# Schedule of the last groups' routing inside expert 0's early tiles: when PE ranks group 6 and how many top-2 steps DVE takes per hidden block

A Trainium2 kernel in raw Bass, reviewed for correctness before it was run.

## The reference

~~~python
import numpy as np
import jax
import jax.numpy as jnp
def _softmax(x, axis=-1):
    return jax.nn.softmax(x, axis=axis)
def _gelu(x):
    return jax.nn.gelu(x, approximate=True)
def _silu(x):
    return jax.nn.silu(x)
def _sigmoid(x):
    return jax.nn.sigmoid(x)
def _layernorm(x, axis=-1, eps=1e-05):
    m = jnp.mean(x, axis=axis, keepdims=True)
    v = jnp.var(x, axis=axis, keepdims=True)
    return (x - m) / jnp.sqrt(v + eps)
def _scatter_add(tgt, idx, src, axis=0):
    return tgt.at[idx].add(src)
def _segment_sum(src, seg, n):
    return jax.ops.segment_sum(src, seg, n)
kernel_name = 'mk_adaln_d1_jaxref_r4_f00bca'
def setup_inputs(seed: int=0):
    np.random.seed(seed)
    _w = jnp.asarray
    def _L0_attn_setup():
        import jax, jax.numpy as jnp
        import numpy as np
        EPS = 1e-08
        def _combine(c1, c2):
            a1, b1 = c1
            a2, b2 = c2
            return (a1 * a2, a2 * b1 + b2)
        key = jax.random.key(seed)
        ks = jax.random.split(key, 5)
        B, S, D = (4, 512, 256)
        H = 2 * D
        x = jax.random.normal(ks[0], (B, S, D), dtype=jnp.float32)
        rms_scale = jnp.ones((D,), dtype=jnp.float32)
        split_scale = jax.random.uniform(ks[1], (D,), dtype=jnp.float32)
        W_K = jax.random.normal(ks[2], (D, H), dtype=jnp.float32) * D ** (-0.5)
        W_ugg = jax.random.normal(ks[3], (D, 3 * H), dtype=jnp.float32) * D ** (-0.5)
        W_out = jax.random.normal(ks[4], (H, D), dtype=jnp.float32) * H ** (-0.5)
        return {'x': x, 'rms_scale': rms_scale, 'split_scale': split_scale, 'W_K': W_K, 'W_ugg': W_ugg, 'W_out': W_out}
    _L0_attn_in = _L0_attn_setup()
    def _L0_ffn_setup():
        import jax, jax.numpy as jnp
        import numpy as np
        N_EMBED = 256
        FFN_HIDDEN = 1024
        NUM_EXPERTS = 8
        TOP_K = 2
        key = jax.random.key(seed)
        ks = jax.random.split(key, 8)
        d, f, E = (N_EMBED, FFN_HIDDEN, NUM_EXPERTS)
        s_d = 1.0 / np.sqrt(d)
        s_f = 1.0 / np.sqrt(f)
        return {'x': jax.random.normal(ks[0], (2, 512, d), dtype=jnp.float32), 'Wg': jax.random.uniform(ks[1], (d, E), jnp.float32, -s_d, s_d), 'bg': jax.random.uniform(ks[2], (E,), jnp.float32, -s_d, s_d), 'W1': jax.random.uniform(ks[3], (E, d, f), jnp.float32, -s_d, s_d), 'b1': jax.random.uniform(ks[4], (E, f), jnp.float32, -s_d, s_d), 'W2': jax.random.uniform(ks[5], (E, f, d), jnp.float32, -s_f, s_f), 'b2': jax.random.uniform(ks[6], (E, d), jnp.float32, -s_f, s_f)}
    _L0_ffn_in = _L0_ffn_setup()
    _L0_c = _w((lambda *s: np.random.randn(*s).astype(np.float32) * 0.05)(4, 256))
    _L0_wmod = _w((lambda *s: np.random.randn(*s).astype(np.float32) * 0.05)(256, 6 * 256) * 256 ** (-0.5))
    _d = {'L0_attn_x': _L0_attn_in['x'], 'L0_attn_rms_scale': _L0_attn_in['rms_scale'], 'L0_attn_split_scale': _L0_attn_in['split_scale'], 'L0_attn_W_K': _L0_attn_in['W_K'], 'L0_attn_W_ugg': _L0_attn_in['W_ugg'], 'L0_attn_W_out': _L0_attn_in['W_out'], 'L0_ffn_Wg': _L0_ffn_in['Wg'], 'L0_ffn_bg': _L0_ffn_in['bg'], 'L0_ffn_W1': _L0_ffn_in['W1'], 'L0_ffn_b1': _L0_ffn_in['b1'], 'L0_ffn_W2': _L0_ffn_in['W2'], 'L0_ffn_b2': _L0_ffn_in['b2'], 'L0_c': _L0_c, 'L0_wmod': _L0_wmod}
    _x0 = _d['L0_attn_x']
    _d['L0_attn_x'] = jax.random.normal(jax.random.fold_in(jax.random.key(seed), 1), (4, 1024, 256), dtype=_x0.dtype)
    del _x0
    return _d
def reference(L0_attn_x, L0_attn_rms_scale, L0_attn_split_scale, L0_attn_W_K, L0_attn_W_ugg, L0_attn_W_out, L0_ffn_Wg, L0_ffn_bg, L0_ffn_W1, L0_ffn_b1, L0_ffn_W2, L0_ffn_b2, L0_c, L0_wmod):
    def _L0_attn_ref(x, rms_scale, split_scale, W_K, W_ugg, W_out):
        import jax, jax.numpy as jnp
        import numpy as np
        EPS = 1e-08
        def _combine(c1, c2):
            a1, b1 = c1
            a2, b2 = c2
            return (a1 * a2, a2 * b1 + b2)
        B, S, D = x.shape
        residual = x
        norm = jnp.linalg.norm(x, axis=-1, keepdims=True) * D ** (-0.5)
        xn = rms_scale * x / (norm + EPS) * split_scale
        K = jax.nn.sigmoid(xn @ W_K)
        u, g_in, g_out = jnp.split(xn @ W_ugg, 3, axis=-1)
        u = u * jax.nn.sigmoid(g_in) * (1.0 - K)
        g_out = jax.nn.sigmoid(g_out)
        Kshift = jnp.concatenate([jnp.zeros_like(K[:, :1]), K[:, :-1]], axis=1)
        _, outputs = jax.lax.associative_scan(_combine, (Kshift, u), axis=1)
        y = outputs * g_out @ W_out
        return y + residual
    def _L0_ffn_ref(x, Wg, bg, W1, b1, W2, b2):
        import jax, jax.numpy as jnp
        import numpy as np
        N_EMBED = 256
        FFN_HIDDEN = 1024
        NUM_EXPERTS = 8
        TOP_K = 2
        gate_scores = jax.nn.softmax(x @ Wg + bg, axis=-1)
        topk_scores, topk_idx = jax.lax.top_k(gate_scores, TOP_K)
        topk_scores = topk_scores / (jnp.sum(topk_scores, axis=-1, keepdims=True) + 1e-08)
        onehot = jax.nn.one_hot(topk_idx, NUM_EXPERTS, dtype=x.dtype)
        combine_w = jnp.einsum('bsk,bske->bse', topk_scores, onehot)
        output = jnp.zeros_like(x)
        for e in range(NUM_EXPERTS):
            h = jax.nn.gelu(x @ W1[e] + b1[e])
            y = h @ W2[e] + b2[e]
            output = output + y * combine_w[..., e:e + 1]
        return output
    x = L0_attn_x
    mod = (_silu(L0_c) @ L0_wmod).reshape(L0_c.shape[0], 6, 1, -1)
    sa, ca, ga, sb, cb, gb = (mod[:, 0], mod[:, 1], mod[:, 2], mod[:, 3], mod[:, 4], mod[:, 5])
    ga = (2 * (ga >= 0) - 1) * jnp.maximum(jnp.abs(ga), 0.25)
    gb = (2 * (gb >= 0) - 1) * jnp.maximum(jnp.abs(gb), 0.25)
    h = _layernorm(x, axis=-1) * (1 + ca) + sa
    x = x + ga * _L0_attn_ref(h, L0_attn_rms_scale, L0_attn_split_scale, L0_attn_W_K, L0_attn_W_ugg, L0_attn_W_out)
    h = _layernorm(x, axis=-1) * (1 + cb) + sb
    x = x + gb * _L0_ffn_ref(h, L0_ffn_Wg, L0_ffn_bg, L0_ffn_W1, L0_ffn_b1, L0_ffn_W2, L0_ffn_b2)
    return x
_drawn_inputs = setup_inputs
def setup_inputs(seed=0):
    import zlib
    import numpy as np
    out = dict(_drawn_inputs(seed))
    spreads = {'L0_attn_rms_scale': (1.0, 0.6)}
    factors = {'L0_attn_split_scale': 4.433,
     'L0_attn_W_K': 8.0,
     'L0_ffn_bg': 8.0,
     'L0_ffn_b1': 25.42,
     'L0_ffn_b2': 8.0}
    for name, (base, spread) in spreads.items():
        noise = np.random.default_rng([zlib.crc32(name.encode()), seed]).standard_normal(out[name].shape)
        drawn = base * np.exp(spread * noise) if base else spread * noise
        out[name] = jnp.asarray(drawn.astype(out[name].dtype))
    for name, factor in factors.items():
        out[name] = (out[name] * factor).astype(out[name].dtype)
    return out
~~~

## The kernel before

This version deadlocked:

~~~text
DeadlockException: Deadlock detected!
simulate(): machine quiescent with 11 timeline(s) still parked — deadlock:
  core 0 I-11243: parked on SemWait { wait: SyncWait { sync_type: semaphore, id: 200, ant_name: Some("s_gelu_done"), wait_mode: sem_ge_reg, wait_value: None, wait_reg: Some("DVE_dve_gelu_done") }, receive_overhead_ns: 7 }
  core 0 I-11245: parked on DeviceAcquire { device: Engine { engine: DVE, component: WAIT_STAGE }, role: OTHER, parts: DeviceParts { mask: 65535, mode: 0 } }
  core 0 I-11247: parked on DeviceAcquire { device: Engine { engine: DVE, component: WAIT_STAGE }, role: OTHER, parts: DeviceParts { mask: 65535, mode: 0 } }
  core 0 I-11249: parked on DeviceAcquire { device: Engine { engine: DVE, component: WAIT_STAGE }, role: OTHER, parts: DeviceParts { mask: 65535, mode: 0 } }
  core 0 I-11251: parked on DeviceAcquire { device: Engine { engine: DVE, component: WAIT_STAGE }, role: OTHER, parts: DeviceParts { mask: 65535, mode: 0 } }
  core 0 I-11252: parked on DeviceAcquire { device: Engine { engine: DVE, component: WAIT_STAGE }, role: OTHER, parts: DeviceParts { mask: 65535, mode: 0 } }
  core 0 I-11253: parked on DeviceAcquire { device: Engine { engine: DVE, component: WAIT_STAGE }, role: OTHER, parts: DeviceParts { mask: 65535, mode: 0 } }
  core 0 I-1429: parked on SemWait { wait: SyncWait { sync_type: semaphore, id: 204, ant_name: Some("s_y_ready"), wait_mode: sem_ge_reg, wait_value: None, wait_reg: Some("Pool_pool_y_ready") }, receive_overhead_ns: 8 }
[cut]
~~~

Parts that the change does not touch are left out, as marked.

~~~python
from contextlib import ExitStack
import concourse.bass as bass
from concourse import mybir
F32 = mybir.dt.float32
F32R = mybir.dt.float32r
BF16 = mybir.dt.bfloat16
I32 = mybir.dt.int32
ALU = mybir.AluOpType
ACT = mybir.ActivationFunctionType
AX = mybir.AxisListType.X
D = 256
H = 512
E = 8
FF = 1024
NF = FF // 128
T = 512
TE = 256
MW = 8
DW = D + MW
NG = 8
NB = 4
TOK = NG * T
CAP = TOK
MAGIC = 0x5F3759DF
THIRD = 3.0 / 8
SENT_6 = 16 * 8 * 2
SENT_8 = 16 * 8 * 4
EARLY = 3
KINDS = (("k_ready", 0), ("in_gated", 2), ("scanned", 1), ("o_gated", 3))
X_LOADED = ("x_loaded0", "x_loaded1", "x_loaded2")
SEMAPHORES = (
# ... lines 32 to 46 left out
def build(nc, x, rms, split, W_K, W_ugg, W_out, Wg, bg, W1, b1, W2, b2, c, wmod, out):
    x_rows = x.rearrange("b s d -> (b s) d")
    out_rows = out.rearrange("b s d -> (b s) d")
    Xd = nc.dram_tensor("disp_x", (E * CAP + E * 256, DW), F32, kind="Internal").ap()
    Xm = Xd.rearrange("r (q c) -> (r q) c", c=MW)
    modd = nc.dram_tensor("mod_rows", (NB, 6 * D), F32, kind="Internal").ap()
    def rows(t, g):
        return t[g * T:(g + 1) * T, :].rearrange("(j p) d -> p j d", p=128)
    with ExitStack() as ctx:
        def sb(stack, name, shape, dt=F32):
            return stack.enter_context(nc.sbuf_tensor(name, shape, dt))
# ... lines 58 to 108 left out
        tp = [ctx.enter_context(nc.psum_tensor(f"tp{i}", [128, 512], F32)) for i in range(2)]
        mm = [ctx.enter_context(nc.psum_tensor(f"mm{i}", [128, 512], F32)) for i in range(4)]
        yb = [ctx.enter_context(nc.psum_tensor(f"yb{i}", [128, 512], F32)) for i in range(2)]
        with ExitStack() as p1:
            WH = sb(p1, "WH", [128, 2, 2048], F32R)
            WL = sb(p1, "WL", [128, 2, 2048], F32R)
# ... lines 115 to 129 left out
        with ExitStack() as p2:
            SH = [None, None]
            SL = [None, None]
# ... lines 133 to 166 left out
        S = {name: ctx.enter_context(nc.semaphore("s_" + name)) for name in SEMAPHORES}
# ... lines 168 to 198 left out
        def split_high(e, n, q):
# ... lines 200 to 202 left out
            done = S["split_high1" if q < 4 else "split_high2"]
            if q < 4 and n > 1:
                e.tensor_copy(SH[n % 2][:, r], wraw[n % 2][:, r]).then_inc(done, 1)
            else:
# ... lines 207 to 247 left out
        def sp_program(e):
# ... lines 249 to 321 left out
            for n in range(E):
# ... lines 323 to 343 left out
                def tile(nth, parts):
                    if n == 0 and nth is None:
                        wait_for_groups()
                    load(rows_of)
# ... lines 348 to 373 left out
        def pool_program(e):
# ... lines 375 to 465 left out
            for g in range(NG):
# ... lines 467 to 481 left out
                if g >= 1:
                    ln2_modulate(g - 1)
                if g % 2 == 1 and g + 1 < NG:
                    gate_wout(g // 2 + 1)
                if g == 2:
# ... lines 487 to 555 left out
        def act_program(e):
# ... lines 557 to 701 left out
            def routing(nth, f):
                if nth == 0 and f == 6:
                    ln2_scale(NG - 1)
                if nth == 1 and f in (4, 5):
                    h2t_copy_last(f - 4)
                if nth == 2 and f == 2:
                    gate_sigmoid(NG - 2)
            for n in range(E):
                def tile(nth, parts):
                    c_ = slice(0, 128 * parts)
                    for f in range(NF):
# ... lines 713 to 716 left out
                        e.activation(mm[f % 4][:, c_], mm[f % 4][:, c_], ACT.Gelu_apprx_tanh, bias=bias)\
                            .then_inc(S["gelu_done"], 1)
                        if n == 0 and nth is not None:
                            if nth < 2 and f in (1, 2, 3, 7):
                                split_high(e, 1, 4 * nth + f % 4)
                            routing(nth, f)
                        if n and nth == 0 and n + 1 < E and f >= 4:
                            split_high(e, n + 1, f)
                    part()
# ... lines 726 to 731 left out
        def pe_program(e):
            rl, due = counter(e, "pe", ("hidden_low", "y_taken", "rows_loaded", "rows_low"))
            def main_part(g, hc, part):
# ... lines 735 to 740 left out
                for q in range(2 * part, 2 * part + 2):
# ... lines 742 to 744 left out
                    for k in range(2):
                        for t, (a, b) in enumerate(((WH, xh), (WH, xl), (WL, xh))):
                            i = e.matmul(mm[q][:, :], a[:, k, c0:c0 + 128], b[:, g % 2, k, :],
                                         start=(k == 0 and t == 0), stop=(k == 1 and t == 2))
                    i.then_inc(S["main_done"], 1)
            def main(g, hc):
                main_part(g, hc, 0)
                main_part(g, hc, 1)
            def turn_xn(g):
                e.wait_ge(S["xn_ready"], g + 1)
                e.wait_ge(S["vec_copied"], 1)
                past(e, "xn_low", 2 * g)
                past(e, "ranks_read", g - 2)
                for k in range(2):
                    for j in range(4):
                        i = e.transpose(tp[k][:, j * 128:(j + 1) * 128], xnb[:, j, k * 128:(k + 1) * 128], ident[:, :])
                    i.then_inc(S["xn_turned"], 1)
            def project(g, hc):
                n = 4 * g + hc
                e.wait_ge(S["o_gated"], n + 1)
                e.wait_ge(S["wout_gated"], g // 2 + 1)
                if hc == 0:
                    past(e, "x2_ready", g)
                for j in range(4):
                    i = e.matmul(yb[j // 2][:, (j % 2) * D:(j % 2 + 1) * D], og[:, n % 2, j * 128:(j + 1) * 128],
                                 wog[:, (g // 2) % 2, hc, :], start=(hc == 0 and j % 2 == 0), stop=(hc == 3),
                                 skip_group_check=True)
                i.then_inc(S["projected"], 1)
            def turn_h2(g):
                e.wait_ge(S["h2_ready"], g + 1)
                e.wait_ge(S["xn_low"], 2 * min(g + 3, NG))
                past(e, "ranks_read", g)
                if g == NG - 2:
                    e.wait_ge(S["early_read"], 1)
                for k in range(2):
                    for j in range(4):
                        i = e.transpose(tp[k][:, j * 128:(j + 1) * 128],
                                        h2all[:, 4 * g + j, k * 128:(k + 1) * 128], ident[:, :])
                    i.then_inc(S["h2_turned"], 1)
            def turn_h2_last(half):
                g = NG - 1
                e.wait_ge(S["h2_ready"], NG)
                e.wait_ge(S["ranks_read"], NG - 1)
                if half:
                    e.wait_ge(S["h2t_copied"], 2 * g + 1)
                for k in range(2):
                    for j in range(2):
                        i = e.transpose(yb[1][:, (2 * k + j) * 128:(2 * k + j + 1) * 128],
                                        h2all[:, 4 * g + 2 * half + j, k * 128:(k + 1) * 128], ident[:, :])
                i.then_inc(S["h2_turned"], 1)
            def logits(g):
                e.wait_ge(S["h2t_copied"], 2 * g + 2)
                e.wait_ge(S["gate_loaded"], 32)
                if g == NG - 2:
                    e.wait_ge(S["x2_ready"], NG)
                o = at_logits(g)
                for j in range(4):
                    for k in range(2):
                        i = e.matmul(o[:, j * E:(j + 1) * E], h2T[:, k, j * 128:(j + 1) * 128], wg[:, k, :],
                                     start=(k == 0), stop=(k == 1))
                i.then_inc(S["logits_done"], 1)
            def rank(g):
                e.wait_ge(S["chosen"], g + 1)
                past(e, "counted", g)
                e.wait_ge(S["const_made"], 7)
                flat = selb[:, :, :].rearrange("p j e -> p (j e)")
                o = at_places(g)
                e.matmul(o, upper[:, :], flat, start=True, stop=False, skip_group_check=True)
                for q in range(1, 4):
                    e.matmul(o[:, E * q:4 * E], ones[:, :], flat[:, 0:E * (4 - q)], start=False, stop=False,
                             skip_group_check=True)
                e.matmul(o, ones[:, :], bc(csum[:, :], 4), start=False, stop=True,
                         skip_group_check=True).then_inc(S["ranked"], 1)
            e.wait_ge(S["const_made"], 6)
            e.wait_ge(S["vec_loaded"], 64)
            e.transpose(tp[0][:, 0:76], vrow[:, :], ident[0:76, 0:76]).then_inc(S["vec_turned"], 1)
            e.wait_ge(S["c_silu"], 1)
            e.wait_ge(S["wmod_loaded"], 16)
            for to, c0 in ((mm[3], D), (yb[0], 0)):
                for k in range(2):
                    i = e.matmul(to[:, 0:D], scT[:, k, 0:1].to_broadcast([128, 128]), wmod_sb[:, k, c0:c0 + D],
                                 start=(k == 0), stop=(k == 1))
                i.then_inc(S["mod_made"], 1)
            for n in range(3):
                if n == 1:
                    e.wait_ge(S["wmod2_loaded"], 16)
                for k in range(2):
                    i = e.matmul(mm[n][0:NB, :], scT[:, k, :], wmod_sb[:, k, n * 512:(n + 1) * 512],
                                 start=(k == 0), stop=(k == 1))
                i.then_inc(S["mod_made"], 1)
            turn_xn(0)
            for g in range(NG):
                last = g == NG - 1
                main_part(g, 0, 0)
                if g >= 2:
                    turn_h2(g - 2)
                main_part(g, 0, 1)
                if g >= 1:
                    project(g - 1, 3)
                if g >= 2:
                    logits(g - 2)
                main(g, 1)
                project(g, 0)
                if g >= 2:
                    rank(g - 2)
                main(g, 2)
                project(g, 1)
                main_part(g, 3, 0)
                if not last:
                    turn_xn(g + 1)
                else:
                    e.wait_ge(S["counted"], NG - 2)
                    e.matmul(early_totals, ones[:, :], csum[:, :], start=True, stop=True).then_inc(S["early_counted"], 1)
                main_part(g, 3, 1)
                if last:
                    turn_h2(g - 1)
                project(g, 2)
            project(NG - 1, 3)
            def count_all():
                for j in range(4):
                    e.matmul(totals, ones[:, :], selb[:, j, :], start=(j == 0), stop=False)
                e.matmul(totals, ones[:, :], csum[:, :], start=False, stop=True).then_inc(S["total_counted"], 1)
            def routing(nth, f):
                if nth == 0 and f == 3:
                    logits(NG - 2)
                if nth == 0 and f == 5:
                    rank(NG - 2)
                if nth == 1 and f in (4, 5):
                    turn_h2_last(f - 4)
                if nth == 1 and f == 7:
                    logits(NG - 1)
                if nth == 2 and f == 4:
                    rank(NG - 1)
                    count_all()
            def turn():
                due("rows_loaded", 32)
                for k in range(2):
                    for j in range(2):
                        i = e.transpose(tp[k][:, j * 128:(j + 1) * 128], xin[:, j, k * 128:(k + 1) * 128], ident[:, :])
                    i.then_inc(S["rows_turned"], 1)
            e.sem_inc(S["layer2_done"], NF)
            e.wait_ge(S["h2t_copied"], 2 * NG - 2)
            turn()
            ks = []
            for n in range(E):
                s = n % 2
                w1h, w1l = (t[s][:, 0:2048].rearrange("p (c n) -> p c n", c=2) for t in (SH, SL))
                w2h, w2l = (t[s][:, 2048:4096].rearrange("p (c n) -> p c n", c=NF) for t in (SH, SL))
                if n == 0:
                    e.wait_ge(S["split_low1"], 4)
                else:
                    split_done(e, n)
                def layer1(f, parts):
                    if f >= 4:
                        due("hidden_low", 1)
                    for k in range(2):
                        for t, (a, b) in enumerate(((w1h, fh), (w1h, fl), (w1l, fh))):
                            i = e.matmul(mm[f % 4][:, 0:TE], a[:, k, f * 128:(f + 1) * 128], b[:, k, :],
                                         start=(k == 0 and t == 0), stop=(k == 1 and t == 2))
                    i.then_inc(S["layer1_done"], 1)
                def layer2(f, parts):
                    if f == 0:
                        due("y_taken", 1)
                    if f >= 4:
                        due("hidden_low", 1)
                    for j in range(parts):
                        for t, (a, b) in enumerate(((hh, w2h), (hh, w2l), (hl, w2h))):
                            i = e.matmul(yb[0][:, j * D:(j + 1) * D], a[:, f, j * 128:(j + 1) * 128], b[:, f, :],
                                         start=(f == 0 and j == 0 and t == 0), stop=(f == NF - 1 and t == 2),
                                         skip_group_check=True)
                    i.then_inc(S["layer2_done"], 1)
                def tile(nth, parts):
                    due("rows_low", 2)
                    for f in range(NF):
                        layer1(f, parts)
                        if f >= 4:
                            if n == 0 and nth == 0 and f % 2 == 0:
                                e.wait_ge(S["split_low1"], 5 + (f - 4) // 2)
                            if parts == 2 or f < NF - 1:
                                layer2(f - 4, parts)
                        if n == 0 and nth is not None:
                            routing(nth, f)
                    if parts == 1:
                        turn()
                        layer2(NF - 5, parts)
                    if n == 0 and nth == 0:
                        e.wait_ge(S["split_low1"], 7)
                    layer2(NF - 4, parts)
                    if parts == 2:
                        turn()
                    for f in range(NF - 3, NF):
                        if n == 0 and nth == 0 and f == NF - 2:
                            e.wait_ge(S["split_low1"], 8)
                        layer2(f, parts)
                for nth in range(1 if n else EARLY):
                    tile(nth, 2)
                if n == 0:
                    e.wait_ge(S["counts_ready"], 2)
                    ks.extend(counts_of(e))
                more_tiles(e, ks, n, tile)
        def dve_program(e):
            rl, due = counter(e, "dve", ("gelu_done", "rows_high", "layer2_done", "y_taken", "y_sent0", "y_sent1", "rows_loaded", "gb_loaded", "dve_c"))
            def rsqrt(v, y, a):
                yield from lk(e, e.tensor_scalar(a.bitcast(I32), v.bitcast(I32), 1, None, ALU.logical_shift_right), "dve_a")
                yield from lk(e, e.tensor_scalar(y.bitcast(I32), a.bitcast(I32), -1, MAGIC, ALU.mult, ALU.add), "dve_a")
                yield from lk(e, e.tensor_tensor(a, y, y, ALU.mult), "dve_a")
                yield from lk(e, e.tensor_tensor(a, a, v, ALU.mult), "dve_a")
                yield from lk(e, e.scalar_tensor_tensor(a, a, -10.0 / 3, a, ALU.add, ALU.mult), "dve_a")
                yield from lk(e, e.scalar_tensor_tensor(y, a, 5.0, y, ALU.add, ALU.mult), "dve_a")
                yield from lk(e, e.tensor_tensor(a, y, y, ALU.mult), "dve_a")
                yield from lk(e, e.scalar_tensor_tensor(a, a, -0.5 * THIRD ** 3, v, ALU.mult, ALU.mult), "dve_a")
                yield from lk(e, e.scalar_tensor_tensor(y, a, 1.5 * THIRD, y, ALU.add, ALU.mult), "dve_a")
            def moments(src, q, y, free, free_n, ready):
                for j in range(4):
                    i = e.bn_stats(bst[:, q, j, :], src[:, j, :])
                yield from lk(e, i, "dve_a")
                for j in range(4):
                    i = e.bn_aggr(mv[:, q, j, :], bst[:, q, j, :])
                yield from lk(e, i, "dve_a")
                v, a = nt[:, 2 * q, :], nt[:, 2 * q + 1, :]
                yield from lk(e, e.tensor_scalar(v, mv[:, q, :, 1], 1e-5, None, ALU.add), "dve_a")
                past(e, free, free_n)
                yield from rsqrt(v, y[:, 0, :], a)
                e.scalar_tensor_tensor(y[:, 1, :], mv[:, q, :, 0], -1.0, y[:, 0, :], ALU.mult, ALU.mult)\
                    .then_inc(S[ready], 1)
            def ln1_stats(g):
                e.wait_ge(S[X_LOADED[g % 3]], 16 * (g // 3 + 1))
                yield from moments(xb[:, g % 3, :, :], 0, rsn[:, g % 2, :, :], "x_scaled", g - 1, "x_stats")
            def ln1_norm(g):
                e.wait_ge(S["h_squared"], g + 1)
                v, y, a, d = (nt[:, q, :] for q in range(4, 8))
                yield from lk(e, e.tensor_scalar(v, ss[:, g % 2, :], 1.0 / D, 1e-34, ALU.mult, ALU.max), "dve_a")
                yield from rsqrt(v, y, a)
                yield from lk(e, e.tensor_tensor(d, v, y, ALU.mult), "dve_a")
                yield from lk(e, e.tensor_scalar(d, d, 1e-8, None, ALU.add), "dve_a")
                past(e, "xn_ready", g - 1)
                e.reciprocal(rin[:, g % 2, :], d).then_inc(S["rms_ready"], 1)
            def weights_low(part, k):
                cols = kinds_of(part)
                e.wait_ge(S["w_high"], 2 * part + k + 1)
                e.scalar_tensor_tensor(WL[:, k, cols], wat[:, k, cols], sv[:, k:k + 1], WH[:, k, cols].bitcast(F32),
                                       ALU.mult, ALU.subtract).then_inc(S["w_low"], 1)
            def mod_guards():
                def guard(n, t, name):
                    m = modr[:, n * D:(n + 1) * D]
                    yield from lk(e, e.scalar_tensor_tensor(t, m, -1.0, m, ALU.mult, ALU.max), name)
                    yield from lk(e, e.tensor_scalar(m, m, 0.0, 2.0, ALU.is_ge, ALU.mult), name)
                    yield from lk(e, e.tensor_scalar(t, t, 0.25, None, ALU.max), name)
                    yield from lk(e, e.scalar_tensor_tensor(m, m, -1.0, t, ALU.add, ALU.mult), name)
                e.wait_ge(S["mod_copied"], 3)
                for n in (1, 4):
# ... lines 996 to 1116 left out
                t, x_, v = (prex[:, q, :, n0:n1] for q in range(1, 4))
                dmp = dump[:, :, n0:n1]
                link(e, e.tensor_tensor(t, x_, dmp, ALU.subtract), "dve_a")
                link(e, e.tensor_tensor(t, t, v, ALU.mult), "dve_a")
                link(e, e.tensor_tensor(t, t, dmp, ALU.add), "dve_a")
                e.tensor_scalar(prei[:, :, n0:n1], t, float(DW // MW), float(D // MW), ALU.mult, ALU.add)\
                    .then_inc(S["pad_places"], 1)
            def pads():
                x_, v = prex[:, 2, :, :], prex[:, 3, :, :]
                link(e, e.tensor_tensor(x_, rt[:, 2, 0:2, :], tq.unsqueeze(2).to_broadcast([128, 2, E]), ALU.subtract),
                     "dve_a")
                link(e, e.tensor_tensor(v, x_, ebase[:, 0:2, :], ALU.is_ge), "dve_a")
                link(e, e.scalar_tensor_tensor(v, selb[:, 0:2, :], 0.5, v, ALU.is_lt, ALU.mult), "dve_a")
                pads_go(0, 1)
            def pads_where():
                a, x_, v = (prex[:, q, :, :] for q in (0, 2, 3))
                link(e, e.tensor_tensor(a, ebase[:, 0:2, :], bc(nf[:, 0, :], 2), ALU.add), "dve_a")
                link(e, e.tensor_tensor(a, x_, a, ALU.is_ge), "dve_a")
                link(e, e.tensor_tensor(v, v, a, ALU.mult), "dve_a")
                pads_go(1, E)
            def counts():
                e.wait_ge(S["total_counted"], 1)
                yield from lk(e, e.tensor_copy(nf[:, 0, :], totals), "dve_a")
                yield from lk(e, e.tensor_scalar(nf[:, 1, :], nf[:, 0, :], -128.0, None, ALU.add), "dve_a")
                e.tensor_scalar(nmint[:, :], nf[:, 1, :], 0.0, None, ALU.max).then_inc(S["counts_ready"], 1)
            def early_rows():
                e.wait_ge(S["early_counted"], 1)
                link(e, e.tensor_copy(early[:, 0:1], early_totals[:, 0:1]), "dve_a")
                e.sem_inc(S["early_read"], 1)
                e.tensor_scalar(early[:, 1:2], early[:, 0:1], float(EARLY * TE), None, ALU.min).then_inc(S["early_places"], 1)
                e.tensor_scalar(earlyint[0:1, 0:1], early[0:1, 0:1], -128.0, 0.0, ALU.add, ALU.max).then_inc(S["early_places"], 1)
                e.tensor_scalar(earlyint[0:1, 2:3], early[0:1, 0:1], float(EARLY * TE), None, ALU.min).then_inc(S["early_places"], 1)
                e.tensor_copy(earlyint[0:1, 1:2], early[0:1, 0:1]).then_inc(S["early_places"], 1)
            def tile_counts():
                yield from lk(e, e.tensor_scalar(nf[:, :, 0], nf[:, :, 0], early[:, 1:2], None, ALU.subtract), "dve_a")
                yield from lk(e, e.tensor_tensor(ncmp[:, :, :, :], nf[:, :, :].unsqueeze(3).to_broadcast([128, 2, E, 14]),
                                                 thr.unsqueeze(1).to_broadcast([128, 2, E, 14]), ALU.is_gt), "dve_a")
                yield from lk(e, e.tensor_reduce(kf2[:, :, :], ncmp[:, :, :, :], AX, ALU.add), "dve_a")
                yield from lk(e, e.scalar_tensor_tensor(kf2[:, 0, :], kf2[:, 0, :], 2.0, kf2[:, 1, :], ALU.add, ALU.add), "dve_a")
                yield from lk(e, e.tensor_tensor(kf2[:, 0, :], kf2[:, 0, :], iof[:, 196:204], ALU.mult), "dve_a")
                yield from lk(e, e.tensor_reduce(kf3[:, 0:2], kf2[:, 0, :].rearrange("p (h i) -> p h i", h=2), AX, ALU.add), "dve_a")
                e.tensor_copy(kpk[:, :], kf3[:, 0:2]).then_inc(S["counts_ready"], 1)
                yield
                yield from lk(e, e.tensor_reduce(kf3[:, 2:3], nf[:, 1, 1:E], AX, ALU.min), "dve_a")
                e.tensor_scalar(few[:, :], kf3[:, 2:3], 0.0, None, ALU.is_lt).then_inc(S["few_ready"], 1)
            weave(ln1_stats(0))
            e.wait_ge(S["mod_made"], 1)
            e.tensor_scalar(mb[:, 0, D:2 * D], mm[3][:, 0:D], 1.0, None, ALU.add).then_inc(S["mod0_copied"], 1)
            e.wait_ge(S["mod_made"], 2)
            e.tensor_copy(mb[:, 0, 0:D], yb[0][:, 0:D]).then_inc(S["mod0_copied"], 1)
            e.wait_ge(S["mod0_copied"], 2)
            e.wait_ge(S["x_scaled"], 1)
            link(e, e.tensor_tensor(hb[:, 0, :, :], hb[:, 0, :, :], bc(mod(0, 1), 4), ALU.mult), "dve_a")
            e.tensor_tensor(hb[:, 0, :, :], hb[:, 0, :, :], bc(mod(0, 0), 4), ALU.add).then_inc(S["h_ready"], 1)
            weights_low(0, 0)
            weights_low(0, 1)
            weave(ln1_norm(0))
            weights_low(1, 0)
            weights_low(1, 1)
            xn_low(0)
            for g in range(NG):
                if g == 0:
                    mod_guards()
                    weave(ln1_stats(1))
                elif g + 2 < NG:
                    weave(ln1_stats(g + 2), ln1_norm(g + 1))
                elif g + 1 < NG:
                    weave(ln1_norm(g + 1))
                recur(g, 0)
                if g >= 1:
                    add_y(g - 1)
                if g >= 2:
                    weave(top2(g - 2))
                recur(g, 1)
                if g == 0:
                    weave(ln1_norm(1), ln1_stats(2))
                weave(*([ln2_stats(g - 1)] if g >= 1 else []), *([place(g - 2), gate_weights(g - 2)] if g >= 2 else []))
                if g == 2:
                    pads()
                recur(g, 2)
                if g + 1 < NG:
                    xn_low(g + 1)
                else:
                    early_rows()
                recur(g, 3)
            g = NG - 1
            for q in range(4):
                split_low(e, 0, q)
            add_y(g)
            e.reg_mov(rl["layer2_done"], NF)
            e.reg_mov(rl["y_taken"], 1)
            e.sem_inc(S["y_taken"], 1)
            e.reg_mov(rl["dve_c"], own["dve_c"])
            def mark(ins):
                ins.then_inc(S["dve_c"], 1)
            def part():
                for k in range(2):
                    due("rows_high", 1)
                    e.tensor_tensor(fl[:, k, :], tp[k][:, 0:TE], fh[:, k, :].bitcast(F32), ALU.subtract)\
                        .then_inc(S["rows_low"], 1)
            def columns():
                due("rows_loaded", 32)
                e.tensor_copy(xm[:, :, :], xin[:, :, D:DW]).then_inc(S["meta_copied"], 1)
            ks = []
            part()
            columns()
            g = NG - 1
            chains = {"stats": ln2_stats(g), "top_6": top2(g - 1), "place_6": place(g - 1), "top_7": top2(g),
                      "place_7": place(g), "counts": counts(), "weights": gate_weights(g - 1), "tiles": tile_counts()}
            def go(n, *names):
                for _ in range(n):
                    for name in names:
                        next(chains[name], None)
            def ln2_last(step):
                hv = h2all[:, 4 * g:4 * g + 4, 0:D]
                if step == 0:
                    e.wait_ge(S["x2_scaled"], NG)
                    link(e, e.tensor_tensor(hv, hv, bc(mod(g // 2, 4), 4), ALU.mult), "dve_a")
                else:
                    e.tensor_tensor(hv, hv, bc(mod(g // 2, 3), 4), ALU.add).then_inc(S["h2_ready"], 1)
            def routing(nth, f):
                if nth == 0:
                    if f < 4:
                        split_low(e, 0, 4 + f)
                    go((0, 1, 2, 2, 5, 9, 0, 0)[f], "stats")
                    go((0, 0, 0, 0, 5, 5, 9, 0)[f], "top_6")
                    if f == 7:
                        go(20, "place_6")
                if nth == 1 and f < 2:
                    ln2_last(f)
                if nth == 1 and f >= 6:
                    split_low(e, 1, f - 6)
                if nth == 2:
                    go((9, 9, 0, 0, 0, 0, 0, 0)[f], "top_7")
                    if f in (2, 3, 4):
                        split_low(e, 1, f)
                    if f == 5:
                        go(20, "place_7", "counts", "weights")
                    if f == 6:
                        go(20, "tiles")
                    if f == 7:
                        pads_where()
            for n in range(E):
                if n == 1:
                    e.wait_ge(S["b2_loaded1"], 16)
                def tile(nth, parts):
                    a, b, c_ = (wsl[:, q, :, :] for q in range(3))
                    at = xm[:, :, 2:4]
                    last = early[:, 0:1] if n == 0 and nth is not None else float((n + 1) * CAP)
                    small = {
                        0: lambda: e.tensor_tensor(a, at, nom[:, :].unsqueeze(2).to_broadcast([128, 2, 2]), ALU.is_ge),
                        1: lambda: e.scalar_tensor_tensor(b, at, last, a, ALU.is_lt, ALU.mult),
                        2: lambda: e.tensor_tensor(c_, b, xm[:, :, 0:2], ALU.mult),
                        3: lambda: e.tensor_reduce(wB[:, :], c_, AX, ALU.add),
                        4: lambda: e.tensor_scalar(nom[:, :], nom[:, :], float(TE), None, ALU.add),
                        5: lambda: e.tensor_copy(tokn[:, :], xm[:, :, 4].bitcast(I32)),
                    }
                    if nth == 0:
                        mark(e.tensor_scalar(nom[:, :], nom0, float(n * CAP), None, ALU.add))
                        due("dve_c", 1)
                    for f in range(NF):
                        due("gelu_done", 1)
                        w_ = slice(0, 128 * parts)
                        e.tensor_tensor(hl[:, f, w_], mm[f % 4][:, w_], hh[:, f, w_].bitcast(F32), ALU.subtract)\
                            .then_inc(S["hidden_low"], 1)
                        if f in small:
                            if f > 0:
                                due("dve_c", 1)
                            mark(small[f]())
                        if n == 0 and nth is not None:
                            routing(nth, f)
                        if n and nth == 0 and n + 1 < E:
                            if f < 4:
                                split_high(e, n + 1, f)
                            if f in range(1, 6):
                                split_low(e, n + 1, f - 1)
                    due("dve_c", 1)
                    part()
                    due("gb_loaded", 32)
                    columns()
                    due("layer2_done", NF)
                    if n == 0 and nth == 0:
                        e.wait_ge(S["b2_loaded0"], 16)
                    e.tensor_tensor(ytmp[:, 0:parts, :], yb[0][:, 0:parts * D].rearrange("p (j d) -> p j d", j=parts),
                                    bc(b2b[:, n, :], parts), ALU.add).then_inc(S["y_taken"], 1)
                    due("y_taken", 1)
                    for j in range(parts):
                        sent = "y_sent1" if j else "y_sent0"
                        if not (nth == 0 and n == 0):
                            due(sent, 16)
                        mark(e.tensor_copy(tokb[:, j:j + 1], tokn[:, j:j + 1]))
                        due("dve_c", 1)
                        e.scalar_tensor_tensor(ysb[:, j, :], ytmp[:, j, :], wB[:, j:j + 1], gbr[:, j, :],
                                               ALU.mult, ALU.mult).then_inc(S["y_ready"], 1)
                for nth in range(1 if n else EARLY):
                    tile(nth, 2)
                if n == 0:
                    e.wait_ge(S["counts_ready"], 2)
                    ks.extend(counts_of(e))
                    mark(e.tensor_scalar(nom[:, :], nom0, early[:, 1:2], None, ALU.add))
                    due("dve_c", 1)
                more_tiles(e, ks, n, tile)
        block = ctx.enter_context(nc.Block())
        @block.sync
        def _(e):
            sp_program(e)
        @block.gpsimd
        def _(e):
            pool_program(e)
        @block.scalar
        def _(e):
            act_program(e)
        @block.tensor
        def _(e):
            pe_program(e)
        @block.vector
        def _(e):
            dve_program(e)
INPUTS = ("L0_attn_x", "L0_attn_rms_scale", "L0_attn_split_scale", "L0_attn_W_K", "L0_attn_W_ugg", "L0_attn_W_out",
          "L0_ffn_Wg", "L0_ffn_bg", "L0_ffn_W1", "L0_ffn_b1", "L0_ffn_W2", "L0_ffn_b2", "L0_c", "L0_wmod")
def kernel(**inputs):
    import numpy as np
    import concourse.bacc as bacc
    from concourse.bass_utils import run_bass_kernel_spmd as run
    nc = bacc.Bacc("TRN2", target_bir_lowering=False, num_devices=1)
    arrays, args = {}, []
    for name in INPUTS:
        a = np.ascontiguousarray(inputs[name])
        arrays["in_" + name] = a
        args.append(nc.dram_tensor("in_" + name, a.shape, mybir.dt.from_np(a.dtype), kind="ExternalInput").ap())
    out = nc.dram_tensor("out_x", (NB, TOK // NB, D), F32, kind="ExternalOutput").ap()
    build(nc, *args, out)
    r = run(nc, [arrays], core_ids=[0])
    return r.results[0]["out_x"]
~~~

## The change

The last two token groups are routed while expert 0's three early tiles already run. Their logits, top-2 choice, ranking and placement are threaded between the hidden blocks `f` on PE, DVE and ACT. The change moves PE's `rank(NG - 2)` from block 5 to block 7 of tile 0 and gives DVE one more `top_6` step at block 5. PE then issues all of tile 0's layer-1 blocks before it waits for the choice, and DVE places group 6 at block 7.

~~~diff
--- before.py
+++ after.py
@@ -866,9 +866,9 @@
                 e.matmul(totals, ones[:, :], csum[:, :], start=False, stop=True).then_inc(S["total_counted"], 1)
             def routing(nth, f):
                 if nth == 0 and f == 3:
                     logits(NG - 2)
-                if nth == 0 and f == 5:
+                if nth == 0 and f == 7:
                     rank(NG - 2)
                 if nth == 1 and f in (4, 5):
                     turn_h2_last(f - 4)
                 if nth == 1 and f == 7:
@@ -1238,9 +1238,9 @@
                 if nth == 0:
                     if f < 4:
                         split_low(e, 0, 4 + f)
                     go((0, 1, 2, 2, 5, 9, 0, 0)[f], "stats")
-                    go((0, 0, 0, 0, 5, 5, 9, 0)[f], "top_6")
+                    go((0, 0, 0, 0, 5, 6, 9, 0)[f], "top_6")
                     if f == 7:
                         go(20, "place_6")
                 if nth == 1 and f < 2:
                     ln2_last(f)
~~~

## The check

The check is the build for the chip, then a run in the instruction-level simulator with its race detector on. The run must end, and the outputs must be finite and agree with the reference within bounds. The ways it can end:

A. it passes
B. a data race: two accesses to the same memory (SBUF, PSUM or DRAM) that nothing orders, a PSUM bank conflict among them
C. a semaphore race: a wait that different increments can meet, or an increment or clear that is not ordered with a wait and can change what the wait sees
D. deadlock or hang: instructions wait on each other for ever, whether the build finds the cycle, the simulator stops, or the run times out
E. NaN or inf turns up in an output or on the way
F. wrong values: finite, but they differ from the reference by more than the check allows
G. a read of memory that was never written or still holds another tile's data, or an access out of bounds
H. the build refuses the kernel: no space, an operand or instruction that the hardware rules do not allow, or a check of the builder such as low-precision accumulation
I. the chip stops the program with an error

## The review, before the run

**The old cycle.** PE stood in `rank(6)` after `layer1(5)`, at `e.wait_ge(S["chosen"], 7)`. DVE had taken only 5+5 steps of `top_6`. It took the rest after `due("gelu_done", 1)` of f=6, which needs `layer1(6)`, queued behind the rank. The parked DVE wait on `gelu_done` fits this.

**The new order, tile 0.**
- PE at f=7 issues `layer1(7)` and `layer2(3)` before `rank(6)`, so GELU 6 and 7 need nothing from the rank.
- DVE has taken 5+6+9 = 20 `top_6` steps by f=6. `top_7` gets only 18 in all, so 20 should be enough. The body of `top2` is not shown.
- DVE at f=7 runs `place_6`, which needs `ranked`. PE reaches that rank without any DVE work from f=7. No cycle remains here.
- `layer1(4..7)` take `hidden_low` 1..4 and `layer2(4..7)` take 5..8. `split_low1` reaches 8 at DVE f=3, ahead of PE's waits for 5 to 8.
- `stats` gets 19 steps by f=5, while `moments` needs about 13. ACT's `ln2_scale` at f=6 is therefore fed.

**Later tiles.**
- `turn_h2_last(0)` needs `h2_ready` 8, which DVE makes at tile 1, f=1. Half 1 needs ACT's copy at f=4.
- `rank(7)` at tile 2, f=4 follows `top_7` at f=0 and 1.
- `place_7` and `counts` at DVE f=5 follow GELU 5, hence `layer1(5)`, hence `count_all`.

**PSUM.** `logits(6)` waits for `x2_ready` 8, and `turn_h2_last` waits for `ranks_read` 7 before filling `yb[1]`. This suggests that group 6's logits and places sit in `yb[1]`. Layer 2 uses `yb[0]` and the row transposes use `tp`, so the later rank meets neither. A `start=True` there clears accumulate bits only in its own bank and quadrants, as the Trainium skill's PSUM page says. `chosen` orders the logits reads before the rank's writes.

**SBUF and own semaphores.** `selb` is read by `rank(6)` and rewritten only by `top_7` in tile 2. `csum` is guarded by `counted` and `ranked`. The extra step only regroups in-order DVE work, and its waits are monotone.

**Least trusted place: preparation of expert 1's weights on ACT.** The old stall came before this could be checked to the end:
`if nth < 2 and f in (1, 2, 3, 7): split_high(e, 1, 4 * nth + f % 4)`
- Tile 0 gives q = 1, 2, 3, 3, because 7 % 4 is 3. Tile 1 gives q = 5, 6, 7, 7.
- Parts 0 and 4 are never split by any shown line. For later experts, DVE covers 0..3 and ACT covers 4..7.
- Each semaphore still gets four increments, so nothing hangs.
- DVE's `split_low(e, 1, 0)` and `split_low(e, 1, 4)` then presumably subtract an `SH[1]` part that does not hold expert 1's weights.
- If `SH[1]` overlays first-phase memory, as the `p1`/`p2` stacks suggest, the values are stale but finite. High plus low nearly restores the weight. However, the low part then has magnitude near 1 against weights of at most 0.0625. Its float32r rounding, and the omitted low×low product, no longer vanish.
- The damage covers W1 with k=0 and f=0..3, and W2 with f=0..1, for every token of expert 1.
- If the bounds are loose, the run could still pass.
- Only hidden lines could supply parts 0 and 4, and the duplicated 3 and 7 argue against that.

**Other numerics.** The moved rank computes the same integers. Shapes and dtypes are unchanged.

Chances: A 0.32, B 0.05, C 0.02, D 0.12, E 0.10, F 0.33, G 0.04, H 0.01, I 0.01.

Forecast: F

## The result

The version read memory that it had not written, or went out of bounds.

~~~text
RuntimeError: Attempt to read data for sbuf tensor SH1 (id: 76) accessed memory that's potentially conflicting with
  - kb (line 57, 
~~~

## The repair

A later version passed the same check. Against the failing version:

~~~diff
--- before.py
+++ after.py
@@ -711,20 +711,20 @@
                     c_ = slice(0, 128 * parts)
                     for f in range(NF):
                         due("layer1_done", 1)
                         due("layer2_done", 1)
                         bias = b1T[:, n * NF + f:n * NF + f + 1]
                         e.activation(hh[:, f, c_], mm[f % 4][:, c_], ACT.Gelu_apprx_tanh, bias=bias)
                         e.activation(mm[f % 4][:, c_], mm[f % 4][:, c_], ACT.Gelu_apprx_tanh, bias=bias)\
                             .then_inc(S["gelu_done"], 1)
                         if n == 0 and nth is not None:
-                            if nth < 2 and f in (1, 2, 3, 7):
-                                split_high(e, 1, 4 * nth + f % 4)
+                            if nth < 2 and f < 4:
+                                split_high(e, 1, 4 * nth + f)
                             routing(nth, f)
                         if n and nth == 0 and n + 1 < E and f >= 4:
                             split_high(e, n + 1, f)
                     part()
                 for nth in range(1 if n else EARLY):
                     tile(nth, 2)
                 if n == 0:
                     e.wait_ge(S["counts_ready"], 2)
                     ks.extend(counts_of(e))
~~~

## Why

The fault is in ACT's preparation of expert 1's weights, which the change does not touch:

`if nth < 2 and f in (1, 2, 3, 7):`
`split_high(e, 1, 4 * nth + f % 4)`

- Tile 0 has nth = 0. Blocks 1, 2, 3 and 7 give parts 1, 2, 3 and 3, because 7 % 4 is 3.
- Tile 1 has nth = 1. The same blocks give parts 5, 6, 7 and 7.
- Parts 0 and 4 of `SH[1]` are therefore not written for expert 1 by any shown line, while parts 3 and 7 are written twice.

The completion count does not reveal this. `done` is `S["split_high1" if q < 4 else "split_high2"]`, and each of the two semaphores gets four calls for expert 1. If each call increments once, as the shown branch does, a wait for four passes with one part missing.

The reads come from DVE. In its `routing`, `split_low(e, 1, f - 6)` runs at tile 1 for f = 6 and 7, so the first call asks for part 0. `split_low(e, 1, f)` runs at tile 2 for f = 2, 3 and 4, so its last call asks for part 4. The body of `split_low` is left out. The pattern of `weights_low` and the hidden-layer split suggests that it subtracts the high part from the raw weight, which reads `SH[1]`.

The tool's message fits. It reports a read of `SH1` that touches memory `potentially conflicting with` `kb`. SH1's bytes overlap those of `kb`, presumably a first-phase buffer whose space the second stack `p2` reuses. With no write through `SH1` to that part, its bytes still belong to `kb`, and the read is refused. The earliest shown read of an unwritten part is DVE's `split_low(e, 1, 0)`. PE's reads through `w1h` for n = 1 come only after expert 0's tiles.

The earlier version had the same ACT lines. Its DVE was parked on `s_gelu_done`. Code order places that at tile 0, f = 6: PE would stand in `rank(6)` after `layer1(5)`, while DVE still owed `top_6` steps behind the GELU of block 6. On that reading DVE never reached tile 1, so the gap could not show. Moving the rank to f = 7 let the program go on to the bad read. The two changed lines did not create the gap.

The repair changes only the condition and the index: `if nth < 2 and f < 4:` and `split_high(e, 1, 4 * nth + f)`. Tile 0 now gives parts 0 to 3 and tile 1 gives parts 4 to 7, each once. This cures the fault, because the missing bytes are produced and the number of increments stays at four per semaphore. The other printed lines of the hunk are context. The repaired version passed with the moved rank and the extra `top_6` step unchanged, so those lines have no fault that the check finds.

The message is cut off. It does not show which engine made the read, its columns or any further overlapping tensors. The width of a part and the call that makes `kb` are also left out; line 57 of the listing is only the `return` of the `sb` helper. Whether part 4 would have been refused in turn was not run.

## On a chip

Yes, judging by the code: nothing shown writes parts 0 and 4 of `SH[1]` for expert 1, so a chip would use whatever bytes lay there as the high half of those weights and presumably derive the low half from them. If `split_low` subtracts the high part, the sum partly makes up for it, so the size of the error is open; this was not run on a chip.

## The review in hindsight

The review named the cause: parts 1, 2, 3, 3 and 5, 6, 7, 7, with `split_low(e, 1, 0)` and `split_low(e, 1, 4)` reading what was never split. It then chose another letter, F, and gave G 0.04.

The step that went wrong is: "If `SH[1]` overlays first-phase memory, as the `p1`/`p2` stacks suggest, the values are stale but finite." It assumed that the simulator would hand those bytes over and let the run reach the comparison. Here the read of `SH1`, a new tensor whose bytes still hold another tensor's data, is exactly case G, and the check stops at the read. The arithmetic on the low part's rounding was therefore not needed.

The shown code carried this far: `with ExitStack() as p1:` is followed by `with ExitStack() as p2:`, inside which `SH` is set up, and the shown calls write nothing to part 0 before DVE's call. The 0.32 on a pass was also high for a gap it had counted out and found no shown line to close.

It was right that the new PE and DVE order has no cycle; the repaired version keeps that order and passed.

## What to carry to other kernels

When a change clears a deadlock, review the code after the old stall as if it were new, because the stalled run did not reach it. Where an index is computed from a sparse set of trips, list its values and compare them with the full set of parts; a semaphore that counts calls reaches its target even when one part is written twice and another never. If the unwritten part lies in space that an earlier buffer used, expect the simulator to refuse the read before any values are compared.
